# Prologue of a fused conv, FFN and fake-quant kernel: quantisation of the FFN weight matrix spread over more pipeline steps and engines

A Trainium2 kernel in raw Bass, reviewed for correctness before it was run.

## The reference

~~~python
import numpy as np
import jax
import jax.numpy as jnp
def _softmax(x, axis=-1):
    return jax.nn.softmax(x, axis=axis)
def _gelu(x):
    return jax.nn.gelu(x, approximate=True)
def _silu(x):
    return jax.nn.silu(x)
def _sigmoid(x):
    return jax.nn.sigmoid(x)
def _layernorm(x, axis=-1, eps=1e-05):
    m = jnp.mean(x, axis=axis, keepdims=True)
    v = jnp.var(x, axis=axis, keepdims=True)
    return (x - m) / jnp.sqrt(v + eps)
def _scatter_add(tgt, idx, src, axis=0):
    return tgt.at[idx].add(src)
def _segment_sum(src, seg, n):
    return jax.ops.segment_sum(src, seg, n)
kernel_name = 'mk_adaln_ffn_d1_seqx_r4_39654d'
def setup_inputs(seed: int=0):
    np.random.seed(seed)
    _w = jnp.asarray
    def _rec_inputs():
        import jax
        import jax.numpy as jnp
        _rk = jax.random.key(seed)
        x = -0.000125 + 0.9999 * jax.random.normal(jax.random.fold_in(_rk, 1), (64, 64, 1024), jnp.float32)
        _lenS = 64 - jax.random.randint(jax.random.fold_in(_rk, 7), (64,), 0, max(1, 64 // 4) + 1, jnp.int32)
        _lenS2 = 64 - jax.random.randint(jax.random.fold_in(_rk, 8), (64,), 0, max(1, 64 // 4) + 1, jnp.int32)
        cond_128 = 0.0061147 + 1.02565 * jax.random.normal(jax.random.fold_in(_rk, 11), (64, 128), jnp.float32)
        fside_S_0 = -0.022604 + 0.987366 * jax.random.normal(jax.random.fold_in(_rk, 12), (64,), jnp.float32)
        return (x, cond_128, fside_S_0)
    x, cond_128, fside_S_0 = _rec_inputs()
    def _L0_cond_setup():
        import jax, jax.numpy as jnp
        import numpy as np
        from jax import lax
        N, C_IN, L = (32, 64, 1024)
        C_OUT, K, GROUPS = (64, 9, 4)
        C_DIM, PAD, STRIDE = (128, 4, 1)
        key = jax.random.key(seed)
        k1, k2, k3, k4, k5 = jax.random.split(key, 5)
        x = jax.random.normal(k1, (N, C_IN, L), dtype=jnp.float32)
        c = jax.random.normal(k2, (N, C_DIM), dtype=jnp.float32)
        weight = jax.random.normal(k3, (C_OUT, C_IN // GROUPS, K), dtype=jnp.float32)
        c_weight = jax.random.normal(k4, (C_OUT, C_DIM), dtype=jnp.float32)
        bias = jax.random.normal(k5, (C_OUT,), dtype=jnp.float32)
        return {'x': x, 'c': c, 'weight': weight, 'c_weight': c_weight, 'bias': bias}
    _L0_cond_all = _L0_cond_setup()
    _L0_cond_in = {k: v for k, v in _L0_cond_all.items() if k in ('weight', 'c_weight')}
    del _L0_cond_all
    def _L0_ffn_setup():
        import jax, jax.numpy as jnp
        import numpy as np
        def _fake_quant(x, bits, axis):
            bound = float(2 ** (bits - 1) - 1)
            absmax = jax.lax.stop_gradient(jnp.max(jnp.abs(x), axis=axis, keepdims=True))
            scale = absmax / bound
            scale = jnp.where(scale == 0.0, jnp.ones_like(scale), scale)
            s = x / scale
            clipped = jnp.clip(s, -bound, bound)
            rounded = clipped + jax.lax.stop_gradient(jnp.round(clipped) - clipped)
            return rounded * scale
        key = jax.random.key(seed)
        k1, k2, k3 = jax.random.split(key, 3)
        B, S, D, F = (4, 512, 1024, 1024)
        x = jax.random.normal(k1, (B, S, D), dtype=jnp.float32)
        kernel = jax.random.normal(k2, (D, F), dtype=jnp.float32) / np.sqrt(D)
        bias = jax.random.normal(k3, (F,), dtype=jnp.float32) * 0.01
        return {'x': x, 'kernel': kernel, 'bias': bias}
    _L0_ffn_all = _L0_ffn_setup()
    _L0_ffn_in = {k: v for k, v in _L0_ffn_all.items() if k in ('kernel', 'bias')}
    del _L0_ffn_all
    return {'x': x, 'cond_128': cond_128, 'fside_S_0': fside_S_0, 'L0_cond_weight': _L0_cond_in['weight'], 'L0_cond_c_weight': _L0_cond_in['c_weight'], 'L0_ffn_kernel': _L0_ffn_in['kernel'], 'L0_ffn_bias': _L0_ffn_in['bias']}
def reference(x, cond_128, fside_S_0, L0_cond_weight, L0_cond_c_weight, L0_ffn_kernel, L0_ffn_bias):
    import jax
    import jax.numpy as jnp
    def _L0_cond_ref(x, c, weight, c_weight, bias):
        import jax, jax.numpy as jnp
        import numpy as np
        from jax import lax
        N, C_IN, L = (32, 64, 1024)
        C_OUT, K, GROUPS = (64, 9, 4)
        C_DIM, PAD, STRIDE = (128, 4, 1)
        out = lax.conv_general_dilated(x, weight, window_strides=(STRIDE,), padding=[(PAD, PAD)], dimension_numbers=('NCH', 'OIH', 'NCH'), feature_group_count=GROUPS)
        ctx = jnp.einsum('nd,od->no', c, c_weight)
        out = out + ctx[:, :, None] + bias[None, :, None]
        return out
    def _L0_ffn_ref(x, kernel, bias):
        import jax, jax.numpy as jnp
        import numpy as np
        def _fake_quant(x, bits, axis):
            bound = float(2 ** (bits - 1) - 1)
            absmax = jax.lax.stop_gradient(jnp.max(jnp.abs(x), axis=axis, keepdims=True))
            scale = absmax / bound
            scale = jnp.where(scale == 0.0, jnp.ones_like(scale), scale)
            s = x / scale
            clipped = jnp.clip(s, -bound, bound)
            rounded = clipped + jax.lax.stop_gradient(jnp.round(clipped) - clipped)
            return rounded * scale
        xq = _fake_quant(x, bits=8, axis=-1)
        kq = _fake_quant(kernel, bits=8, axis=0)
        y = jnp.einsum('bsd,df->bsf', xq, kq)
        bq16 = _fake_quant(bias, bits=16, axis=-1)
        y = y + bq16[None, None, :]
        out = _fake_quant(y, bits=8, axis=-1)
        return out
    x = x + _L0_ffn_ref(_L0_cond_ref(x, cond_128, L0_cond_weight, L0_cond_c_weight, fside_S_0), L0_ffn_kernel, L0_ffn_bias)
    return x
_drawn_inputs = setup_inputs
def setup_inputs(seed=0):
    import zlib
    import numpy as np
    out = dict(_drawn_inputs(seed))
    spreads = {}
    factors = {'L0_ffn_bias': 52.705}
    for name, (base, spread) in spreads.items():
        noise = np.random.default_rng([zlib.crc32(name.encode()), seed]).standard_normal(out[name].shape)
        drawn = base * np.exp(spread * noise) if base else spread * noise
        out[name] = jnp.asarray(drawn.astype(out[name].dtype))
    for name, factor in factors.items():
        out[name] = (out[name] * factor).astype(out[name].dtype)
    return out
~~~

## The kernel before

This version passed the check below.

~~~python
from contextlib import ExitStack
import concourse.bass as bass
from concourse import mybir
ALU = mybir.AluOpType
ACT = mybir.ActivationFunctionType
F32 = mybir.dt.float32
F32R = mybir.dt.float32r
BF16 = mybir.dt.bfloat16
I16 = mybir.dt.int16
AX_X = mybir.AxisListType.X
P = 128
N, C, L = 64, 64, 1024
GROUPS, TAPS, C_DIM = 4, 9, 128
CG = C // GROUPS
Q = P // CG
BLOCKS = L // Q
WIN = BLOCKS + 1
PAD = TAPS // 2
TILES = N * C // P
NG = 2 * GROUPS
F = 1024
HALF = 512
PARTS = 3
CK = PARTS * TILES
TINY = 2.0 ** -126
DENSE = 4
LEVELS = DENSE + 1
SUM = DENSE + 2
STORE = SUM + 1
UNROLL = 4
RING = 4
def build(nc, xw, xr, wt, cond_t, cw_t, cond_bias, ker, bias, out):
    with ExitStack() as ctx:
        def sb(name, shape, dt):
            return ctx.enter_context(nc.sbuf_tensor(name, shape, dt))
        def ps(name, shape, dt=F32):
            return ctx.enter_context(nc.psum_tensor(name, shape, dt))
        def sem(name):
            return ctx.enter_context(nc.semaphore(name))
        ident = sb("ident", [P, P], F32)
        ident_b = sb("ident_b", [P, P], BF16)
        ones = sb("ones", [P, P], F32)
        warm = sb("warm", [P, 2], F32)
        select = sb("select", [CK, TILES], BF16)
        w_raw = sb("w_raw", [P, 2, Q, GROUPS, CG], F32)
        w_hi = sb("w_hi", [P, 2, GROUPS, Q, CG], F32R)
        w_lo = sb("w_lo", [P, 2, GROUPS, Q, CG], F32R)
        condt = sb("condt", [C_DIM, N], F32)
        cond3 = sb("cond3", [C_DIM, 2, PARTS, TILES], F32)
        cwt = sb("cwt", [C_DIM, C], F32)
        cbias = sb("cbias", [CK, C], F32)
        ctx_f = sb("ctx_f", [CK, 2, C], F32)
        ctx_rest = sb("ctx_rest", [CK, 2, 2, C], F32)
        ctx_part = sb("ctx_part", [CK, PARTS, 2, C], BF16)
        ctx3 = sb("ctx3", [CK, 2, GROUPS, Q, CG], BF16)
        k_raw = sb("k_raw", [P, Q, F], F32)
        k_max = sb("k_max", [P, F], F32)
        k_maxt = sb("k_maxt", [P, Q], F32)
        k_scale = sb("k_scale", [P, Q], F32)
        k_inv = sb("k_inv", [P, Q], F32)
        k_scale_b = sb("k_scale_b", [P, F], F32)
        k_inv_b = sb("k_inv_b", [P, F], F32)
        k_int = sb("k_int", [P, Q, HALF], I16)
        kq = sb("kq", [P, Q, F], BF16)
        b_row = sb("b_row", [P, F], F32)
        b_stat = sb("b_stat", [P, 4], F32)
        b_int = sb("b_int", [P, F], I16)
        bq = sb("bq", [P, F], F32)
        xwin = sb("xwin", [P, RING, NG * WIN], F32)
        x_hi = sb("x_hi", [P, 2, 2, GROUPS, WIN], F32R)
        x_lo = sb("x_lo", [P, 2, 2, GROUPS, WIN], F32R)
        col_max = sb("col_max", [P, 2, NG], F32)
        row_max = sb("row_max", [NG, 2, CG], F32)
        scale_s = sb("scale_s", [NG, 2, CG], F32)
        inv_s = sb("inv_s", [NG, 2, CG], F32)
        inv_q = sb("inv_q", [NG, 2, Q, CG], F32)
        scale_d = sb("scale_d", [NG, 2, NG, CG], F32)
        spread = sb("spread", [P, UNROLL, NG + 1], F32)
        a_int = sb("a_int", [P, 2, NG * BLOCKS], I16)
        a_lev = sb("a_lev", [P, 2, NG * BLOCKS], BF16)
        a_t = sb("a_t", [P, RING, Q, NG, CG], BF16)
        y = sb("y", [P, 2, F], F32)
        y_max = sb("y_max", [P, 2], F32)
        y_scale = sb("y_scale", [P, 2], F32)
        y_inv = sb("y_inv", [P, 2], F32)
        y_int = sb("y_int", [P, 2, F], I16)
        xrow = sb("xrow", [P, 2, F], F32)
        o_sb = sb("o_sb", [P, RING, F], F32)
        conv_ps = ps("conv_ps", [P, 2, 2, HALF])
        dense_ps = ps("dense_ps", [P, 2, HALF])
        small_ps = ps("small_ps", [P, HALF])
        turn_ps = ps("turn_ps", [P, NG, P], BF16)
        s = {name: sem(name) for name in (
            "cond_in", "w_in", "b_in", "ones_made", "ident_made", "ident_b_made", "warm_made",
            "select_made", "cond_made",
            "ctx_mm", "ctx_sum", "ctx_p1", "ctx_r1", "ctx_p2", "ctx_r2", "ctx_p3", "ctx_made",
            "w_hi_made", "w_made", "k_max_made", "k_turned", "k_maxt_made", "k_scale_made",
            "k_inv_made", "k_inv_spread", "k_inv_copied", "k_scale_spread", "k_scale_copied",
            "k_rounded", "k_divided", "k_rounded_act", "k_made", "b_max_made", "b_scale_made", "b_inv_made",
            "b_rounded", "b_made",
            "hi_made", "lo_made", "conv_made", "col_max_made", "col_turned", "row_max_made",
            "scale_made", "inv_made", "inv_repeated", "diag_made", "inv_spread", "inv_copied",
            "spread_copied", "a_rounded",
            "a_lev_made", "a_turned", "a_made", "dense_made", "scaled", "biased0", "biased1",
            "y_max_made", "y_scale_made", "y_inv_made", "y_rounded", "y_dequantised", "summed")}
        xwin_in = [sem(f"xwin_in{i}") for i in range(RING)]
        xrow_in = [sem(f"xrow_in{i}") for i in range(2)]
        k_in = [sem(f"k_in{i}") for i in range(2)]
        stored = [sem(f"stored{i}") for i in range(RING)]
        block = ctx.enter_context(nc.Block())
        def wait(eng, name, value):
            if isinstance(value, int) and value <= 0:
                return
            eng.wait_ge(s[name] if isinstance(name, str) else name, value)
        def steps(eng, step, first, last):
            lo = 2 * UNROLL
            hi = TILES - UNROLL
            for k in range(first, lo):
                step(k, k % UNROLL, k // UNROLL)
            with eng.Fori(lo // UNROLL, hi // UNROLL) as turn:
                for ph in range(UNROLL):
                    step(turn * UNROLL + ph, ph, turn)
            for k in range(hi, last):
                step(k, k % UNROLL, k // UNROLL)
        def there(t):
            return not isinstance(t, int) or 0 <= t < TILES
        def first_steps(k, n):
            return isinstance(k, int) and k == n
        def transfers(turn, ph, ahead, ring):
            return turn * (UNROLL // ring) + (ph + ahead) // ring + 1
        def half(h):
            return slice(h * HALF, (h + 1) * HALF)
        k_rows = ker.rearrange("(b q) f -> b q f", q=Q)
        @block.sync
        def _(sp):
            for ch in range(2):
                sp.dma_start(w_raw[:, ch].rearrange("p q g o -> p (q g o)"), wt[ch]
                             ).then_inc(s["w_in"], 16)
            sp.dma_start(xwin[:, 0, :], xw[0]).then_inc(xwin_in[0], 16)
            sp.dma_start(k_raw[:, :, half(0)], k_rows[:, :, half(0)]).then_inc(k_in[0], 16)
            sp.dma_start(xwin[:, 1, :], xw[1]).then_inc(xwin_in[1], 16)
            sp.dma_start(k_raw[:, :, half(1)], k_rows[:, :, half(1)]).then_inc(k_in[1], 16)
            for t in range(2, RING):
                sp.dma_start(xwin[:, t, :], xw[t]).then_inc(xwin_in[t], 16)
            sp.dma_start(b_row[:], bias.partition_broadcast(P)).then_inc(s["b_in"], 16)
            def step(k, ph, turn):
                if there(k + RING - 1) and not first_steps(k, 0):
                    wait(sp, "lo_made", k)
                    at = (ph + RING - 1) % RING
                    sp.dma_start(xwin[:, at, :], xw[k + RING - 1]).then_inc(xwin_in[at], 16)
                if there(k - SUM + 2):
                    wait(sp, "summed", k - SUM + 1)
                    sp.dma_start(xrow[:, ph % 2, :], xr[k - SUM + 2]
                                 ).then_inc(xrow_in[ph % 2], 16)
                if there(k - STORE):
                    wait(sp, "summed", k - STORE + 1)
                    at = (ph - STORE) % RING
                    sp.dma_start(out[k - STORE], o_sb[:, at, :]).then_inc(stored[at], 16)
            steps(sp, step, 0, TILES + STORE)
            for at in range(RING):
                sp.wait_ge(stored[at], 16 * (TILES // RING))
        @block.gpsimd
        def _(pool):
            pool.memset(ones[:], 1.0).then_inc(s["ones_made"], 1)
            pool.wait_ge(s["ones_made"], 1)
            pool.affine_select(out=ident[:], in_=ones[:], compare_op=ALU.is_equal, fill=0.0,
                               base=0, pattern=[[-1, P]], channel_multiplier=1
                               ).then_inc(s["ident_made"], 1)
            def step(k, ph, turn):
                t = k - SUM
                if there(t):
                    wait(pool, "y_dequantised", t + 1)
                    wait(pool, xrow_in[ph % 2], 16 * transfers(turn, ph, -SUM, 2))
                    o = o_sb[:, (ph - SUM) % RING, :]
                    pool.tensor_tensor(o, o, xrow[:, ph % 2, :], ALU.add).then_inc(s["summed"], 1)
                t = k + 1
                if there(t):
                    wait(pool, "hi_made", t + 1)
                    wait(pool, "conv_made", t - 1)
                    pool.tensor_tensor(x_lo[:, (ph + 1) % 2].rearrange("p n g b -> p (n g b)"),
                                       xwin[:, (ph + 1) % RING, :],
                                       x_hi[:, (ph + 1) % 2].bitcast(F32)
                                       .rearrange("p n g b -> p (n g b)"), ALU.subtract
                                       ).then_inc(s["lo_made"], 1)
                if first_steps(k, 2):
                    pool.wait_ge(s["k_inv_copied"], 2)
                    for q in range(1, Q, 2):
                        pool.tensor_tensor(k_raw[:, q, half(1)], k_raw[:, q, half(1)],
                                           k_inv_b[:, half(1)], ALU.mult
                                           ).then_inc(s["k_divided"], 1)
                t = k - DENSE
                if there(t):
                    wait(pool, "b_made", 1)
                    wait(pool, "scaled", 2 * t + 1)
                    pool.tensor_tensor(y[:, ph % 2, half(0)], y[:, ph % 2, half(0)],
                                       bq[:, half(0)], ALU.add).then_inc(s["biased0"], 1)
            steps(pool, step, -1, TILES + SUM)
        @block.scalar
        def _(act):
            act.dma_start(condt[:], cond_t).then_inc(s["cond_in"], 16)
            act.dma_start(cwt[:], cw_t).then_inc(s["cond_in"], 16)
            act.dma_start(cbias[:], cond_bias.partition_broadcast(CK)).then_inc(s["cond_in"], 16)
            act.wait_ge(s["ones_made"], 1)
            act.activation(warm[:], ones[:, 0:2], ACT.Copy, scale=ones[:, 2:3]
                           ).then_inc(s["warm_made"], 1)
            act.wait_ge(s["w_in"], 32)
            for ch in range(2):
                act.copy(w_hi[:, ch], w_raw[:, ch].rearrange("p q g o -> p g q o")
                         ).then_inc(s["w_hi_made"], 1)
            def k_copy(h):
                act.wait_ge(s["k_inv_spread"], h + 1)
                act.copy(k_inv_b[:, half(h)], dense_ps[:, h, :]).then_inc(s["k_inv_copied"], 1)
                act.wait_ge(s["k_scale_spread"], h + 1)
                act.copy(k_scale_b[:, half(h)], dense_ps[:, h, :]
                         ).then_inc(s["k_scale_copied"], 1)
            def k_cast(h):
                for q in range(Q):
                    if h == 0:
                        act.wait_ge(s["k_rounded"], q + 1)
                    elif q % 2 == 0:
                        act.wait_ge(s["k_rounded"], Q + q // 2 + 1)
                    else:
                        act.wait_ge(s["k_divided"], q // 2 + 1)
                        act.copy(k_int[:, q], k_raw[:, q, half(1)]).then_inc(s["k_rounded_act"], 1)
                        act.wait_ge(s["k_rounded_act"], q // 2 + 1)
                    act.copy(kq[:, q, half(h)], k_int[:, q]).then_inc(s["k_made"], 1)
            def bias_levels():
                act.wait_ge(s["b_inv_made"], 1)
                act.activation(b_int[:], b_row[:], ACT.Copy, scale=b_stat[:, 2:3]
                               ).then_inc(s["b_rounded"], 1)
                act.wait_ge(s["b_rounded"], 1)
                act.activation(bq[:], b_int[:], ACT.Copy, scale=b_stat[:, 1:2]
                               ).then_inc(s["b_made"], 1)
            def step(k, ph, turn):
                t, at = k - 2, ph % 2
                if there(t):
                    wait(act, "a_rounded", t + 1)
                    wait(act, "a_turned", t - 1)
                    act.copy(a_lev[:, at], a_int[:, at]).then_inc(s["a_lev_made"], 1)
                t = k + 1
                if there(t):
                    wait(act, xwin_in[(ph + 1) % RING], 16 * transfers(turn, ph, 1, RING))
                    wait(act, "conv_made", t - 1)
                    wait(act, "lo_made", t - 1)
                    act.copy(x_hi[:, (ph + 1) % 2].rearrange("p n g b -> p (n g b)"),
                             xwin[:, (ph + 1) % RING, :]).then_inc(s["hi_made"], 1)
                t = k - 2
                if there(t):
                    wait(act, "a_turned", t + 1)
                    wait(act, "dense_made", 2 * (t - RING) + 2)
                    act.copy(a_t[:, (ph - 2) % RING].rearrange("b q j o -> b j q o"),
                             turn_ps[:].rearrange("b j (q o) -> b j q o", q=Q)
                             ).then_inc(s["a_made"], 1)
                t, at = k - LEVELS, (ph - LEVELS) % 2
                if there(t):
                    wait(act, "y_dequantised", t - 1)
                    wait(act, "y_inv_made", t + 1)
                    act.activation(y_int[:, at], y[:, at, :], ACT.Copy, scale=y_inv[:, at:at + 1]
                                   ).then_inc(s["y_rounded"], 1)
                    o_at = (ph - LEVELS) % RING
                    wait(act, stored[o_at], 16 * (transfers(turn, ph, -LEVELS, RING) - 1))
                    wait(act, "y_rounded", t + 1)
                    act.activation(o_sb[:, o_at, :], y_int[:, at], ACT.Copy,
                                   scale=y_scale[:, at:at + 1]).then_inc(s["y_dequantised"], 1)
                if first_steps(k, 1):
                    k_copy(0)
                    k_cast(0)
                if first_steps(k, 2):
                    k_copy(1)
                    k_cast(1)
                    bias_levels()
            steps(act, step, -1, TILES + LEVELS)
        @block.tensor
        def _(pe):
            pe.wait_ge(s["cond_made"], 1)
            for ns in range(2):
                mm = pe.matmul(small_ps[0:CK, ns * C:(ns + 1) * C],
                               cond3[:, ns].rearrange("d p t -> d (p t)"), cwt[:],
                               start=True, stop=True)
            mm.then_inc(s["ctx_mm"], 1)
            def conv(t, at, g):
                bank, i = g // 2, g % 2
                if g == 0:
                    wait(pe, "lo_made", t + 1)
                    wait(pe, "a_rounded", t - 1)
                if i == 0:
                    for c in range(4):
                        pe.matmul(conv_ps[:, at, bank, c * BLOCKS:(c + 1) * BLOCKS],
                                  ctx3[:, c % 2, g + c // 2].rearrange("k q o -> k (q o)"),
                                  select[:, bass.ds(t, 1)].to_broadcast([CK, BLOCKS]),
                                  start=(c == 0), stop=False, skip_group_check=True)
                for ch in range(2):
                    for x, w in ((x_lo, w_hi), (x_hi, w_lo), (x_hi, w_hi)):
                        mm = pe.matmul(
                            conv_ps[:, at, bank, 2 * i * BLOCKS:2 * (i + 1) * BLOCKS]
                            .rearrange("p (n b) -> p n b", n=2),
                            w[:, ch, g].rearrange("p q o -> p (q o)"),
                            x[:, at, :, g, ch:ch + BLOCKS],
                            start=False, stop=False, skip_group_check=True)
                if g == GROUPS - 1:
                    mm.then_inc(s["conv_made"], 1)
            def turn_max(t, at):
                wait(pe, "col_max_made", t + 1)
                wait(pe, "spread_copied", t)
                pe.transpose(small_ps[0:NG, 0:P], col_max[:, at], ident[:]
                             ).then_inc(s["col_turned"], 1)
            def spread_scales(t, at):
                wait(pe, "inv_repeated", t + 1)
                pe.matmul(small_ps[:, P:P + NG], inv_q[:, at].rearrange("j q o -> j (q o)"),
                          ident[0:NG, 0:NG], start=True, stop=True)
                pe.transpose(small_ps[:, P + NG:P + 2 * NG],
                             scale_d[:, at].rearrange("j i o -> j (i o)"), ident[0:NG, 0:NG]
                             ).then_inc(s["inv_spread"], 1)
            def turn_levels(t, at):
                wait(pe, "a_lev_made", t + 1)
                wait(pe, "a_made", t)
                for j in range(NG):
                    mm = pe.transpose(turn_ps[:, j, :], a_lev[:, at, j * BLOCKS:(j + 1) * BLOCKS],
                                      ident_b[:])
                mm.then_inc(s["a_turned"], 1)
            def dense(t, at, h):
                if h == 0:
                    wait(pe, "a_made", t + 1)
                wait(pe, "scaled", 2 * t - 1 + h)
                for q in range(Q):
                    mm = pe.matmul(dense_ps[:, h, :], a_t[:, at, q].rearrange("b j o -> b (j o)"),
                                   kq[:, q, half(h)], start=(q == 0), stop=(q == Q - 1))
                mm.then_inc(s["dense_made"], 1)
            tiles_of_half = HALF // P
            def k_turn(h):
                pe.wait_ge(s["k_max_made"], h + 1)
                for j in range(tiles_of_half):
                    mm = pe.transpose(dense_ps[:, h, j * P:(j + 1) * P],
                                      k_max[:, h * HALF + j * P:h * HALF + (j + 1) * P], ident[:])
                mm.then_inc(s["k_turned"], 1)
            def k_spread(h):
                for src, ready, done in ((k_inv, "k_inv_made", "k_inv_spread"),
                                         (k_scale, "k_inv_copied", "k_scale_spread")):
                    pe.wait_ge(s[ready], h + 1)
                    for j in range(tiles_of_half):
                        f = h * tiles_of_half + j
                        mm = pe.matmul(dense_ps[:, h, j * P:(j + 1) * P],
                                       src[:, f:f + 1].to_broadcast([P, P]), ident[:],
                                       start=True, stop=True)
                    mm.then_inc(s[done], 1)
            pe.wait_ge(s["ident_b_made"], 1)
            pe.wait_ge(s["w_made"], 1)
            pe.wait_ge(s["ctx_made"], 1)
            def step(k, ph, turn):
                at, before = ph % 2, (ph - 1) % 2
                if there(k):
                    conv(k, at, 0)
                if there(k - 1):
                    turn_max(k - 1, before)
                if there(k):
                    conv(k, at, 1)
                if there(k - 2):
                    turn_levels(k - 2, at)
                if there(k):
                    conv(k, at, 2)
                    conv(k, at, 3)
                if first_steps(k, 0):
                    k_turn(0)
                if there(k - 1):
                    spread_scales(k - 1, before)
                if first_steps(k, DENSE):
                    pe.wait_ge(s["k_made"], 2 * Q)
                if there(k - DENSE):
                    dense(k - DENSE, (ph - DENSE) % RING, 0)
                    dense(k - DENSE, (ph - DENSE) % RING, 1)
                if first_steps(k, 1):
                    k_spread(0)
                    k_turn(1)
                if first_steps(k, 2):
                    k_spread(1)
            steps(pe, step, 0, TILES + DENSE)
        @block.vector
        def _(dve):
            dve.wait_ge(s["ident_made"], 1)
            dve.tensor_copy(ident_b[:], ident[:]).then_inc(s["ident_b_made"], 1)
            for part in range(PARTS):
                rows = slice(part * TILES, (part + 1) * TILES)
                dve.tensor_copy(select[rows, :], ident[rows, rows]).then_inc(s["select_made"], 1)
            dve.wait_ge(s["cond_in"], 48)
            dve.tensor_copy(cond3[:], condt[:].rearrange("d (t n) -> d n t", n=2).unsqueeze(2)
                            .to_broadcast([C_DIM, 2, PARTS, TILES])).then_inc(s["cond_made"], 1)
            dve.wait_ge(s["ctx_mm"], 1)
            dve.tensor_tensor(ctx_f[:], small_ps[0:CK, 0:2 * C].rearrange("k (n c) -> k n c", n=2),
                              cbias[:].unsqueeze(1).to_broadcast([CK, 2, C]), ALU.add
                              ).then_inc(s["ctx_sum"], 1)
            dve.wait_ge(s["ctx_sum"], 1)
            dve.tensor_copy(ctx_part[:, 0], ctx_f[:]).then_inc(s["ctx_p1"], 1)
            dve.wait_ge(s["ctx_p1"], 1)
            dve.tensor_tensor(ctx_rest[:, 0], ctx_f[:], ctx_part[:, 0], ALU.subtract
                              ).then_inc(s["ctx_r1"], 1)
            dve.wait_ge(s["ctx_r1"], 1)
            dve.tensor_copy(ctx_part[:, 1], ctx_rest[:, 0]).then_inc(s["ctx_p2"], 1)
            dve.wait_ge(s["ctx_p2"], 1)
            dve.tensor_tensor(ctx_rest[:, 1], ctx_rest[:, 0], ctx_part[:, 1], ALU.subtract
                              ).then_inc(s["ctx_r2"], 1)
            dve.wait_ge(s["ctx_r2"], 1)
            dve.tensor_copy(ctx_part[:, 2], ctx_rest[:, 1]).then_inc(s["ctx_p3"], 1)
            dve.wait_ge(s["ctx_p3"], 1)
            dve.wait_ge(s["select_made"], PARTS)
            for part in range(PARTS):
                rows = slice(part * TILES, (part + 1) * TILES)
                for ns in range(2):
                    ins = dve.tensor_copy(
                        ctx3[rows, ns], ctx_part[rows, part, ns]
                        .rearrange("k (g o) -> k g o", g=GROUPS).unsqueeze(2)
                        .to_broadcast([TILES, GROUPS, Q, CG]))
            ins.then_inc(s["ctx_made"], 1)
            dve.wait_ge(s["w_hi_made"], 2)
            for ch in range(2):
                ins = dve.tensor_tensor(w_lo[:, ch], w_raw[:, ch].rearrange("p q g o -> p g q o"),
                                        w_hi[:, ch].bitcast(F32), ALU.subtract)
            ins.then_inc(s["w_made"], 1)
            tiles_of_half = HALF // P
            def k_maxima(h):
                dve.wait_ge(k_in[h], 16)
                dve.tensor_reduce(k_max[:, half(h)],
                                  k_raw[:, :, half(h)].rearrange("p q f -> p f q"), AX_X, ALU.max,
                                  apply_absolute_value=True).then_inc(s["k_max_made"], 1)
            def k_scales(h):
                cols = slice(h * tiles_of_half, (h + 1) * tiles_of_half)
                dve.wait_ge(s["k_turned"], h + 1)
                dve.tensor_reduce(k_maxt[:, cols],
                                  dense_ps[:, h, :].rearrange("p (j b) -> p j b", b=P),
                                  AX_X, ALU.max).then_inc(s["k_maxt_made"], 1)
                dve.wait_ge(s["k_maxt_made"], h + 1)
                dve.tensor_scalar(k_scale[:, cols], k_maxt[:, cols], 1.0 / 127, TINY, ALU.mult,
                                  ALU.max).then_inc(s["k_scale_made"], 1)
                dve.wait_ge(s["k_scale_made"], h + 1)
                dve.reciprocal(k_inv[:, cols], k_scale[:, cols]).then_inc(s["k_inv_made"], 1)
            def k_round(h):
                dve.wait_ge(s["k_inv_copied"], h + 1)
                for q in range(0, Q, 1 + h):
                    if h == 1:
                        dve.wait_ge(s["k_made"], q + 1)
                    dve.tensor_tensor(k_int[:, q], k_raw[:, q, half(h)], k_inv_b[:, half(h)],
                                      ALU.mult).then_inc(s["k_rounded"], 1)
            def bias_scale():
                dve.wait_ge(s["b_in"], 16)
                dve.tensor_reduce(b_stat[:, 0:1], b_row[:], AX_X, ALU.max,
                                  apply_absolute_value=True).then_inc(s["b_max_made"], 1)
                dve.wait_ge(s["b_max_made"], 1)
                dve.tensor_scalar(b_stat[:, 1:2], b_stat[:, 0:1], 1.0 / 32767, TINY, ALU.mult,
                                  ALU.max).then_inc(s["b_scale_made"], 1)
                dve.wait_ge(s["b_scale_made"], 1)
                dve.reciprocal(b_stat[:, 2:3], b_stat[:, 1:2]).then_inc(s["b_inv_made"], 1)
            def scale_half(t, at, ring_at, h):
                wait(dve, "dense_made", 2 * t + h + 1)
                wait(dve, "y_rounded", t - 1)
                if first_steps(t, 0):
                    dve.wait_ge(s["k_scale_copied"], 2)
                dve.scalar_tensor_tensor(out=y[:, at, half(h)], in0=dense_ps[:, h, :],
                                         scalar=spread[:, ring_at, NG:NG + 1],
                                         in1=k_scale_b[:, half(h)],
                                         op0=ALU.mult, op1=ALU.mult).then_inc(s["scaled"], 1)
            def step(k, ph, turn):
                t, at = k - 1, (ph - 1) % 2
                late, late_at = k - LEVELS, (ph - LEVELS) % 2
                m = slice(late_at, late_at + 1)
                if there(t):
                    wait(dve, "conv_made", t + 1)
                    wait(dve, "col_turned", t - 1)
                    dve.tensor_reduce(col_max[:, at],
                                      conv_ps[:, at].rearrange("p n (j b) -> p (n j) b", b=BLOCKS),
                                      AX_X, ALU.max, apply_absolute_value=True
                                      ).then_inc(s["col_max_made"], 1)
                if there(late):
                    scale_half(late, late_at, (ph - LEVELS) % UNROLL, 1)
                if there(t):
                    wait(dve, "col_turned", t + 1)
                    dve.tensor_reduce(row_max[:, at],
                                      small_ps[0:NG, 0:P].rearrange("j (q o) -> j o q", q=Q),
                                      AX_X, ALU.max).then_inc(s["row_max_made"], 1)
                if there(late):
                    wait(dve, "scaled", 2 * late + 2)
                    dve.tensor_tensor(y[:, late_at, half(1)], y[:, late_at, half(1)],
                                      bq[:, half(1)], ALU.add).then_inc(s["biased1"], 1)
                if there(t):
                    wait(dve, "row_max_made", t + 1)
                    wait(dve, "diag_made", t - 1)
                    dve.tensor_scalar(scale_s[:, at], row_max[:, at], 1.0 / 127, TINY, ALU.mult,
                                      ALU.max).then_inc(s["scale_made"], 1)
                if there(t):
                    wait(dve, "scale_made", t + 1)
                    dve.reciprocal(inv_s[:, at], scale_s[:, at]).then_inc(s["inv_made"], 1)
                    wait(dve, "inv_spread", t - 1)
                    dve.tensor_tensor(scale_d[:, at],
                                      scale_s[:, at].unsqueeze(1).to_broadcast([NG, NG, CG]),
                                      ident[0:NG, 0:NG].unsqueeze(2).to_broadcast([NG, NG, CG]),
                                      ALU.mult).then_inc(s["diag_made"], 1)
                    wait(dve, "inv_made", t + 1)
                    dve.tensor_copy(inv_q[:, at], inv_s[:, at].unsqueeze(1)
                                    .to_broadcast([NG, Q, CG])).then_inc(s["inv_repeated"], 1)
                if there(late):
                    wait(dve, "biased0", late + 1)
                    wait(dve, "biased1", late + 1)
                    dve.tensor_reduce(y_max[:, m], y[:, late_at, :], AX_X, ALU.max,
                                      apply_absolute_value=True).then_inc(s["y_max_made"], 1)
                if there(t):
                    wait(dve, "inv_spread", t + 1)
                    dve.tensor_copy(spread[:, (ph - 1) % UNROLL, 0:NG], small_ps[:, P:P + NG]
                                    ).then_inc(s["inv_copied"], 1)
                    dve.tensor_reduce(spread[:, (ph - 1) % UNROLL, NG:NG + 1],
                                      small_ps[:, P + NG:P + 2 * NG], AX_X, ALU.max
                                      ).then_inc(s["spread_copied"], 1)
                if there(late):
                    wait(dve, "y_max_made", late + 1)
                    wait(dve, "y_dequantised", late - 1)
                    dve.tensor_scalar(y_scale[:, m], y_max[:, m], 1.0 / 127, TINY, ALU.mult,
                                      ALU.max).then_inc(s["y_scale_made"], 1)
                if there(t):
                    wait(dve, "inv_copied", t + 1)
                    wait(dve, "a_lev_made", t - 1)
                    dve.tensor_tensor(a_int[:, at].rearrange("p (j b) -> p j b", b=BLOCKS),
                                      conv_ps[:, at].rearrange("p n (j b) -> p (n j) b", b=BLOCKS),
                                      spread[:, (ph - 1) % UNROLL, 0:NG].unsqueeze(2)
                                      .to_broadcast([P, NG, BLOCKS]), ALU.mult
                                      ).then_inc(s["a_rounded"], 1)
                if there(late):
                    wait(dve, "y_scale_made", late + 1)
                    dve.reciprocal(y_inv[:, m], y_scale[:, m]).then_inc(s["y_inv_made"], 1)
                if there(k - DENSE):
                    scale_half(k - DENSE, (ph - DENSE) % 2, (ph - DENSE) % UNROLL, 0)
                if first_steps(k, 0):
                    k_maxima(0)
                if first_steps(k, 1):
                    k_scales(0)
                    k_maxima(1)
                    k_round(0)
                if first_steps(k, 2):
                    k_scales(1)
                    k_round(1)
                    bias_scale()
            steps(dve, step, 0, TILES + LEVELS)
def kernel(x, cond_128, fside_S_0, L0_cond_weight, L0_cond_c_weight, L0_ffn_kernel, L0_ffn_bias):
    import numpy as np
    import concourse.bacc as bacc
    from concourse.bass_utils import run_bass_kernel_spmd
    x = np.asarray(x).reshape(TILES, 2, GROUPS, CG, L)
    padded = np.pad(x, ((0, 0),) * 4 + ((PAD, PAD),))
    windows = padded.reshape(TILES, 2, GROUPS, CG, WIN, Q)[..., ::-1].transpose(0, 5, 3, 1, 2, 4)
    taps = np.asarray(L0_cond_weight).reshape(GROUPS, CG, CG, TAPS)[..., ::-1].transpose(2, 3, 0, 1)
    taps = np.pad(taps.reshape(CG, TAPS, C), ((0, 0), (Q - 1, Q - 1), (0, 0)))
    toeplitz = np.stack([np.stack([taps[:, Q * (1 - ch) + u:Q * (1 - ch) + u + Q]
                                   for u in range(Q)]) for ch in range(2)])
    arrays = {
        "x_windows": windows.reshape(TILES, P, NG * WIN),
        "x_rows": x.transpose(0, 2, 1, 3, 4).reshape(TILES, P, L),
        "taps": toeplitz.reshape(2, P, Q * C),
        "cond_t": np.asarray(cond_128).T,
        "c_weight_t": np.asarray(L0_cond_c_weight).T,
        "cond_bias": np.asarray(fside_S_0),
        "ffn_kernel": np.asarray(L0_ffn_kernel),
        "ffn_bias": np.asarray(L0_ffn_bias),
    }
    arrays = {k: np.ascontiguousarray(v) for k, v in arrays.items()}
    nc = bacc.Bacc("TRN2", target_bir_lowering=False, num_devices=1)
    args = [nc.dram_tensor(k, v.shape, mybir.dt.from_np(v.dtype), kind="ExternalInput").ap()
            for k, v in arrays.items()]
    out = nc.dram_tensor("out", (TILES, P, F), F32, kind="ExternalOutput").ap()
    build(nc, *args, out)
    got = run_bass_kernel_spmd(nc, [arrays], core_ids=[0]).results[0]["out"]
    return np.ascontiguousarray(got.reshape(TILES, GROUPS, 2, CG, F).transpose(0, 2, 1, 3, 4)
                                ).reshape(N, C, F)
~~~

## The change

The change shortens the pipeline's start-up by spreading the quantisation of the FFN weight over steps 0 to 4 instead of packing it into steps 0 to 2. Odd row blocks of both column halves are now divided on GPSIMD and rounded on ScalarE, while even blocks are rounded on VectorE. The spreading of the inverse scales and of the scales becomes separate TensorE pieces placed between the conv stages. The first dense product starts on column half 0 once eight weight blocks are cast, and waits for the other eight only before half 1.

~~~diff
--- before.py
+++ after.py
@@ -95,10 +95,10 @@
             "select_made", "cond_made",
             "ctx_mm", "ctx_sum", "ctx_p1", "ctx_r1", "ctx_p2", "ctx_r2", "ctx_p3", "ctx_made",
             "w_hi_made", "w_made", "k_max_made", "k_turned", "k_maxt_made", "k_scale_made",
             "k_inv_made", "k_inv_spread", "k_inv_copied", "k_scale_spread", "k_scale_copied",
-            "k_rounded", "k_divided", "k_rounded_act", "k_made", "b_max_made", "b_scale_made", "b_inv_made",
-            "b_rounded", "b_made",
+            "k_rounded", "k_divided", "k_rounded_act", "k_made", "b_max_made", "b_scale_made",
+            "b_inv_made", "b_rounded", "b_made",
             "hi_made", "lo_made", "conv_made", "col_max_made", "col_turned", "row_max_made",
             "scale_made", "inv_made", "inv_repeated", "diag_made", "inv_spread", "inv_copied",
             "spread_copied", "a_rounded",
             "a_lev_made", "a_turned", "a_made", "dense_made", "scaled", "biased0", "biased1",
@@ -165,8 +165,13 @@
             pool.wait_ge(s["ones_made"], 1)
             pool.affine_select(out=ident[:], in_=ones[:], compare_op=ALU.is_equal, fill=0.0,
                                base=0, pattern=[[-1, P]], channel_multiplier=1
                                ).then_inc(s["ident_made"], 1)
+            def k_divide(h):
+                pool.wait_ge(s["k_inv_copied"], h + 1)
+                for q in range(1, Q, 2):
+                    pool.tensor_tensor(k_raw[:, q, half(h)], k_raw[:, q, half(h)],
+                                       k_inv_b[:, half(h)], ALU.mult).then_inc(s["k_divided"], 1)
             def step(k, ph, turn):
                 t = k - SUM
                 if there(t):
                     wait(pool, "y_dequantised", t + 1)
@@ -181,14 +186,12 @@
                                        xwin[:, (ph + 1) % RING, :],
                                        x_hi[:, (ph + 1) % 2].bitcast(F32)
                                        .rearrange("p n g b -> p (n g b)"), ALU.subtract
                                        ).then_inc(s["lo_made"], 1)
-                if first_steps(k, 2):
-                    pool.wait_ge(s["k_inv_copied"], 2)
-                    for q in range(1, Q, 2):
-                        pool.tensor_tensor(k_raw[:, q, half(1)], k_raw[:, q, half(1)],
-                                           k_inv_b[:, half(1)], ALU.mult
-                                           ).then_inc(s["k_divided"], 1)
+                if first_steps(k, 1):
+                    k_divide(0)
+                if first_steps(k, 3):
+                    k_divide(1)
                 t = k - DENSE
                 if there(t):
                     wait(pool, "b_made", 1)
                     wait(pool, "scaled", 2 * t + 1)
@@ -206,25 +209,26 @@
             act.wait_ge(s["w_in"], 32)
             for ch in range(2):
                 act.copy(w_hi[:, ch], w_raw[:, ch].rearrange("p q g o -> p g q o")
                          ).then_inc(s["w_hi_made"], 1)
-            def k_copy(h):
+            def k_inv_copy(h):
                 act.wait_ge(s["k_inv_spread"], h + 1)
                 act.copy(k_inv_b[:, half(h)], dense_ps[:, h, :]).then_inc(s["k_inv_copied"], 1)
+            def k_scale_copy(h):
                 act.wait_ge(s["k_scale_spread"], h + 1)
                 act.copy(k_scale_b[:, half(h)], dense_ps[:, h, :]
                          ).then_inc(s["k_scale_copied"], 1)
-            def k_cast(h):
-                for q in range(Q):
-                    if h == 0:
-                        act.wait_ge(s["k_rounded"], q + 1)
-                    elif q % 2 == 0:
-                        act.wait_ge(s["k_rounded"], Q + q // 2 + 1)
-                    else:
-                        act.wait_ge(s["k_divided"], q // 2 + 1)
-                        act.copy(k_int[:, q], k_raw[:, q, half(1)]).then_inc(s["k_rounded_act"], 1)
-                        act.wait_ge(s["k_rounded_act"], q // 2 + 1)
+            def k_cast_odd(h):
+                for i in range(Q // 2):
+                    q = 2 * i + 1
+                    act.wait_ge(s["k_divided"], h * Q // 2 + i + 1)
+                    act.copy(k_int[:, q], k_raw[:, q, half(h)]).then_inc(s["k_rounded_act"], 1)
+                    act.wait_ge(s["k_rounded_act"], h * Q // 2 + i + 1)
                     act.copy(kq[:, q, half(h)], k_int[:, q]).then_inc(s["k_made"], 1)
+            def k_cast_even(h):
+                for i in range(Q // 2):
+                    act.wait_ge(s["k_rounded"], h * Q // 2 + i + 1)
+                    act.copy(kq[:, 2 * i, half(h)], k_int[:, 2 * i]).then_inc(s["k_made"], 1)
             def bias_levels():
                 act.wait_ge(s["b_inv_made"], 1)
                 act.activation(b_int[:], b_row[:], ACT.Copy, scale=b_stat[:, 2:3]
                                ).then_inc(s["b_rounded"], 1)
@@ -262,13 +266,19 @@
                     wait(act, "y_rounded", t + 1)
                     act.activation(o_sb[:, o_at, :], y_int[:, at], ACT.Copy,
                                    scale=y_scale[:, at:at + 1]).then_inc(s["y_dequantised"], 1)
                 if first_steps(k, 1):
-                    k_copy(0)
-                    k_cast(0)
+                    k_inv_copy(0)
                 if first_steps(k, 2):
-                    k_copy(1)
-                    k_cast(1)
+                    k_scale_copy(0)
+                    k_cast_odd(0)
+                if first_steps(k, 3):
+                    k_inv_copy(1)
+                    k_cast_even(0)
+                if first_steps(k, 4):
+                    k_scale_copy(1)
+                    k_cast_even(1)
+                    k_cast_odd(1)
                     bias_levels()
             steps(act, step, -1, TILES + LEVELS)
         @block.tensor
         def _(pe):
@@ -332,18 +342,21 @@
                 for j in range(tiles_of_half):
                     mm = pe.transpose(dense_ps[:, h, j * P:(j + 1) * P],
                                       k_max[:, h * HALF + j * P:h * HALF + (j + 1) * P], ident[:])
                 mm.then_inc(s["k_turned"], 1)
-            def k_spread(h):
-                for src, ready, done in ((k_inv, "k_inv_made", "k_inv_spread"),
-                                         (k_scale, "k_inv_copied", "k_scale_spread")):
-                    pe.wait_ge(s[ready], h + 1)
-                    for j in range(tiles_of_half):
-                        f = h * tiles_of_half + j
-                        mm = pe.matmul(dense_ps[:, h, j * P:(j + 1) * P],
-                                       src[:, f:f + 1].to_broadcast([P, P]), ident[:],
-                                       start=True, stop=True)
-                    mm.then_inc(s[done], 1)
+            def k_spread(h, src, done):
+                for j in range(tiles_of_half):
+                    f = h * tiles_of_half + j
+                    mm = pe.matmul(dense_ps[:, h, j * P:(j + 1) * P],
+                                   src[:, f:f + 1].to_broadcast([P, P]), ident[:],
+                                   start=True, stop=True)
+                mm.then_inc(s[done], 1)
+            def k_spread_inv(h):
+                pe.wait_ge(s["k_inv_made"], h + 1)
+                k_spread(h, k_inv, "k_inv_spread")
+            def k_spread_scale(h):
+                pe.wait_ge(s["k_inv_copied"], h + 1)
+                k_spread(h, k_scale, "k_scale_spread")
             pe.wait_ge(s["ident_b_made"], 1)
             pe.wait_ge(s["w_made"], 1)
             pe.wait_ge(s["ctx_made"], 1)
             def step(k, ph, turn):
@@ -360,20 +373,25 @@
                     conv(k, at, 2)
                     conv(k, at, 3)
                 if first_steps(k, 0):
                     k_turn(0)
+                if first_steps(k, 2):
+                    k_spread_scale(0)
+                    k_turn(1)
+                if first_steps(k, 3):
+                    k_spread_inv(1)
                 if there(k - 1):
                     spread_scales(k - 1, before)
+                if first_steps(k, 1):
+                    k_spread_inv(0)
                 if first_steps(k, DENSE):
-                    pe.wait_ge(s["k_made"], 2 * Q)
+                    k_spread_scale(1)
+                    pe.wait_ge(s["k_made"], Q)
                 if there(k - DENSE):
                     dense(k - DENSE, (ph - DENSE) % RING, 0)
+                    if first_steps(k, DENSE):
+                        pe.wait_ge(s["k_made"], 2 * Q)
                     dense(k - DENSE, (ph - DENSE) % RING, 1)
-                if first_steps(k, 1):
-                    k_spread(0)
-                    k_turn(1)
-                if first_steps(k, 2):
-                    k_spread(1)
             steps(pe, step, 0, TILES + DENSE)
         @block.vector
         def _(dve):
             dve.wait_ge(s["ident_made"], 1)
@@ -433,13 +451,14 @@
                 dve.wait_ge(s["k_scale_made"], h + 1)
                 dve.reciprocal(k_inv[:, cols], k_scale[:, cols]).then_inc(s["k_inv_made"], 1)
             def k_round(h):
                 dve.wait_ge(s["k_inv_copied"], h + 1)
-                for q in range(0, Q, 1 + h):
+                for i in range(Q // 2):
                     if h == 1:
-                        dve.wait_ge(s["k_made"], q + 1)
-                    dve.tensor_tensor(k_int[:, q], k_raw[:, q, half(h)], k_inv_b[:, half(h)],
-                                      ALU.mult).then_inc(s["k_rounded"], 1)
+                        dve.wait_ge(s["k_made"], Q // 2 + i + 1)
+                    dve.tensor_tensor(k_int[:, 2 * i], k_raw[:, 2 * i, half(h)],
+                                      k_inv_b[:, half(h)], ALU.mult
+                                      ).then_inc(s["k_rounded"], 1)
             def bias_scale():
                 dve.wait_ge(s["b_in"], 16)
                 dve.tensor_reduce(b_stat[:, 0:1], b_row[:], AX_X, ALU.max,
                                   apply_absolute_value=True).then_inc(s["b_max_made"], 1)
@@ -526,14 +545,15 @@
                 if there(k - DENSE):
                     scale_half(k - DENSE, (ph - DENSE) % 2, (ph - DENSE) % UNROLL, 0)
                 if first_steps(k, 0):
                     k_maxima(0)
+                    k_scales(0)
                 if first_steps(k, 1):
-                    k_scales(0)
                     k_maxima(1)
-                    k_round(0)
                 if first_steps(k, 2):
                     k_scales(1)
+                    k_round(0)
+                if first_steps(k, 3):
                     k_round(1)
                     bias_scale()
             steps(dve, step, 0, TILES + LEVELS)
 def kernel(x, cond_128, fside_S_0, L0_cond_weight, L0_cond_c_weight, L0_ffn_kernel, L0_ffn_bias):
~~~

## The check

The check is the build for the chip, then a run in the instruction-level simulator with its race detector on. The run must end, and the outputs must be finite and agree with the reference within bounds. The ways it can end:

A. it passes
B. a data race: two accesses to the same memory (SBUF, PSUM or DRAM) that nothing orders, a PSUM bank conflict among them
C. a semaphore race: a wait that different increments can meet, or an increment or clear that is not ordered with a wait and can change what the wait sees
D. deadlock or hang: instructions wait on each other for ever, whether the build finds the cycle, the simulator stops, or the run times out
E. NaN or inf turns up in an output or on the way
F. wrong values: finite, but they differ from the reference by more than the check allows
G. a read of memory that was never written or still holds another tile's data, or an access out of bounds
H. the build refuses the kernel: no space, an operand or instruction that the hardware rules do not allow, or a check of the builder such as low-precision accumulation
I. the chip stops the program with an error

## The review, before the run

Constants: Q=8, TILES=32, DENSE=4, LEVELS=5. All moved work runs in the unrolled steps 0 to 7, so the `Fori` body is unchanged.

**Counts.**
- `k_divided`: GPSIMD makes 1..4 at step 1 and 5..8 at step 3. ACT waits for `h * Q // 2 + i + 1`, which is 1..4 and then 5..8.
- `k_rounded`: DVE makes 1..4 at step 2 and 5..8 at step 3. `k_cast_even` waits for the same numbers.
- `k_made`: odd(0) gives 1..4, even(0) 5..8, even(1) 9..12, odd(1) 13..16. PE's wait for `Q` therefore covers all of half 0, and `2 * Q` covers half 1.
- Each of these semaphores has one incrementing engine.

**`k_int`.** DVE overwrites even block 2i after `k_made >= Q // 2 + i + 1`, which is exactly the half-0 cast of that block. Odd blocks belong to ACT alone, and its read-after-write is guarded by `k_rounded_act`. Safe.

**`k_raw`.** The in-place multiply of half h follows `k_maxima(h)` through `k_turned`, `k_inv_made`, `k_inv_spread` and `k_inv_copied`. DVE reads only even blocks afterwards. `k_maxima(1)` can overlap `k_divide(0)`, but they touch different columns. Safe.

**`dense_ps` banks.** Each bank goes transpose, DVE maximum, inverse spread, ACT copy, scale spread, ACT copy, dense. Each hand-over has a wait. The last one uses `k_made`, whose increments follow `k_scale_copy(h)` in ACT's order. Safe.

**Deadlock.** PE step 2 needs `k_inv_copied` 1 (ACT step 1) and `k_max_made` 2 (DVE step 1). PE step 3 needs `k_inv_made` 2 (DVE step 2). DVE step 3 needs `k_made` 8 (ACT step 3). PE step 4 waits for `k_made` 16 (ACT step 4), after PE has already issued the `turn_levels(2)` and `k_spread_scale(1)` that ACT step 4 needs. No cycle.

**Numerics.** Odd half-0 blocks take the multiply-then-ACT-round path that half 1 already used.

**`bq`: least trust.** ACT writes it in `bias_levels()`, with `act.activation(bq[:], b_int[:], ...)` incrementing `b_made`. There are two readers:
- GPSIMD reads half 0 after `wait(pool, "b_made", 1)`.
- DVE reads half 1 in `biased1`, and its only direct wait there is `wait(dve, "scaled", 2 * late + 2)`, a DVE semaphore.

Before the change `bias_levels()` ran at ACT step 2. DVE step 4 waits for `a_lev_made >= 2` (t=3), an increment from ACT step 3. ACT's program order therefore put the `bq` write before the first `biased1` at DVE step 5. That ordering was incidental.

Now `bias_levels()` is the last work of ACT step 4, so DVE needs an ACT step 5 event or `b_made`. Everything it has learnt before `biased1` of tile 0 falls short:
- `a_lev_made` 2 comes from ACT step 3.
- `k_scale_copied` 2 comes before the half-1 casts.
- `dense_made` 2 depends on `k_made` 16, whose cast immediately precedes `bias_levels()`.
- `conv_made` 5 and `col_turned` 5 depend on `lo_made` 5 and 6. Those need `hi_made` 5 and 6, the latter from the early part of ACT step 4. GPSIMD produces `lo_made` 6 before its own `b_made` wait.
- `biased0`, which would carry `b_made`, is awaited only before `y_max`, after `biased1`.

So the write of `bq[:, half(1)]` and tile 0's read are unordered.

By time the write probably wins. After `k_made` 16, ACT needs two 1024-element activations, about 2.3 µs by the timing on the Trainium skill's "ScalarE: Activation LUTs" page. DVE must first wait for eight 512-column matmuls, then do `scale_half`, then wait for a transpose behind PE's next conv group. Values may therefore come out right, and an uninitialised read is less likely. A detector that follows semaphore ordering should still report the pair. Later tiles are covered: `biased0` 1 carries `b_made` to DVE.

Chances: A 8%, B 84%, C 1%, D 2%, E 1%, F 1%, G 2%, H 1%, I 0%.

Forecast: B

## The result

The version failed with a data race.

~~~text
RaceCondition: Single-core race (core 0)
READ(bq) without proper synchronization with prior op WRITE(bq) which is Activation instruction #48, but this READ is only synchronized with Activation instructions through #46.
Prior Instruction I-544 : ACT Activation wait:S[b_rounded]>=1 out=[dt.float32@bq_set:[[1024, 128], [1, 1024]]] in=[dt.int16@b_int_set:[[1024, 128], [1, 1024]], 0, dt.float32@b_stat_set+1:[[4, 128], [1, 1]], 0] func=ActivationFunctionType.Copy  update:S[b_made]++1
Current Instruction I-2159 : DVE TensorTensor wait:S[scaled]>=2 out=[dt.float32@y_set+512:[[2048, 128], [1, 512]]] in=[dt.float32@y_set+512:[[2048, 128], [1, 512]], dt.float32@bq_set+512:[[1024, 128], [1, 512]]] op=AluOpType.add  update:S[biased1]++1
~~~

## The repair

A later version passed the same check. Against the failing version:

~~~diff
--- before.py
+++ after.py
@@ -496,6 +496,8 @@
                                       AX_X, ALU.max).then_inc(s["row_max_made"], 1)
                 if there(late):
                     wait(dve, "scaled", 2 * late + 2)
+                    if first_steps(late, 0):
+                        dve.wait_ge(s["b_made"], 1)
                     dve.tensor_tensor(y[:, late_at, half(1)], y[:, late_at, half(1)],
                                       bq[:, half(1)], ALU.add).then_inc(s["biased1"], 1)
                 if there(t):
~~~

## Why

The fault is a missing order between ScalarE's write of `bq` and VectorE's first read of its upper half.

**Writer.** `bias_levels()` does `act.activation(bq[:], b_int[:], ACT.Copy, scale=b_stat[:, 1:2]` and increments `b_made`. In the failing version it is the last call under ScalarE's `if first_steps(k, 4):`.

**Reader.** In VectorE's `step`, the add of `bq[:, half(1)]` that increments `biased1` waits only for `wait(dve, "scaled", 2 * late + 2)`. `scaled` is incremented by VectorE itself. For `late` = 0 (k = 5) the wait is `scaled >= 2`, which is the wait printed on the reading instruction. The operand `bq_set+512` is `half(1)`.

**What the tool's numbers say.** Count ScalarE's instructions, waits excluded:
- three `dma_start`, one `warm`, two `w_hi`: 6;
- step -1 has one `x_hi` copy, and step 0 has one: 8;
- step 1 has `x_hi` and `k_inv_copy(0)`: 10;
- step 2 has `a_lev`, `x_hi`, `a_t`, `k_scale_copy(0)` and eight in `k_cast_odd(0)`: 22;
- step 3 has the same three tile copies, `k_inv_copy(1)` and four even casts: 30;
- step 4 has the three tile copies, `k_scale_copy(1)`, four even casts and eight copies in `k_cast_odd(1)`: 46;
- `bias_levels()` then writes `b_int` (47) and `bq` (48).

So #46 is the last cast into `kq`, the sixteenth increment of `k_made`. TensorE waits for `2 * Q` before `dense` of half 1. VectorE waits for `dense_made >= 2` before `scale_half` of that half. That chain is the latest ScalarE event VectorE has learnt of, and it stops two instructions short of the `bq` write.

The other chains reach no further. `conv_made` 5 is issued before TensorE's `2 * Q` wait. `col_turned` 5 is issued after it, in TensorE step 5, and so reaches #46 as well; through `lo_made` 6 it reaches only the `x_hi` copy early in ScalarE step 4. `biased0` would bring `b_made` along, because GPSIMD waits for it, but VectorE waits for `biased0` only after the `biased1` add.

**Why the earlier version passed.** There `bias_levels()` ran at ScalarE step 2. VectorE's step 4 waits for `a_lev_made >= 2`, an increment of ScalarE step 3. ScalarE's program order therefore placed the `bq` write ahead of the read. The read never had its own wait. Moving the writer two steps later put the write past that increment.

**Repair.** The two added lines wait for `b_made >= 1` when `late` is 0, just before the add. `b_made` is incremented by the very instruction that writes `bq`, so the producer is now ordered before the consumer. This cures the race. `late` = 0 falls in the unrolled first steps, where `k` is an integer, so `first_steps` is true once. `bq` is written once, and VectorE's program order covers every later tile. The added wait closes no cycle: `b_made` needs `bias_scale()` from VectorE step 3 and the ScalarE work before it, none of which needs VectorE step 5. The repair holds no other lines, and the repaired version passed.

The evidence does not settle whether the read would in fact come early on a chip. The report concerns order, not values. Moving `bias_levels()` back to an earlier step was not run.

## On a chip

Nothing orders the two engines on a chip either: the Trainium skill's big-picture architecture page says the engines run in parallel, joined only by semaphores, and that unsynchronised access to shared memory is a real hazard. If VectorE got there first, tile 0's upper half would take whatever SBUF held in place of the bias, with no error raised by anything in this code. How likely that is was not measured; VectorE has matmuls and other waits to pass first, so the write may usually win.

## The review in hindsight

The review forecast B and named the buffer, the half, the tile and the two engines that the tool reported.

The deciding step was to take a buffer whose own lines the diff does not change and ask what orders its second reader: "DVE reads half 1 in `biased1`, and its only direct wait there is `wait(dve, "scaled", 2 * late + 2)`, a DVE semaphore." It then found an edge that had covered the read before, `a_lev_made >= 2` from ScalarE step 3, and saw that the writer had moved to ScalarE step 4.

It also went through other chains into VectorE. It identified the nearest one, `dense_made` 2 through `k_made` 16, "whose cast immediately precedes `bias_levels()`". That agrees with the tool's "only synchronized with Activation instructions through #46" against a write at #48. It kept order and time apart, noting that the write probably wins by time while the pair stays unordered. One omission does no harm: for `col_turned` 5 it names only `lo_made`, though that increment also follows TensorE's wait for `k_made` 16, which reaches no further than #46.

## What to carry to other kernels

When work moves to a later pipeline step, list every reader of what it writes, including readers the diff does not touch, and find the wait that orders each one. A read may have been safe only because some unrelated later increment of the same engine was awaited; moving the writer past that increment opens a race. A wait in one reader, here GPSIMD's on `b_made`, does nothing for another reader until a semaphore carries it there before the read. Give each engine that reads a buffer made once its own wait on the producer's semaphore ahead of its first read.
